# A change to a kernel

A Trainium2 kernel in raw Bass. Each change is traced through the code before it is run; then its result is given, and at the end why.

## The inputs

From the reference program:

~~~python
kernel_name = 'mk_adaln_attn_ffn_d1_seqx_r4_ac83b5'
~~~

The reference program's inputs, by name, type and shape:

~~~text
x: float32 [2, 1024, 256]
cond_8: float32 [2, 8]
L0_cond_W_base: float32 [256, 256]
L0_cond_b_base: float32 [256]
L0_cond_As: float32 [8, 16, 256]
L0_cond_Bs: float32 [8, 256, 16]
L0_attn_in_proj_w: float32 [1024, 256]
L0_attn_out_proj_w: float32 [256, 512]
L0_attn_conv_w_f: float32 [512, 4]
L0_attn_conv_b_f: float32 [512]
L0_attn_x_proj_w_f: float32 [48, 512]
L0_attn_dt_proj_w_f: float32 [512, 16]
L0_attn_dt_proj_b_f: float32 [512]
L0_attn_A_log_f: float32 [512, 16]
L0_attn_D_f: float32 [512]
L0_attn_conv_w_r: float32 [512, 4]
L0_attn_conv_b_r: float32 [512]
L0_attn_x_proj_w_r: float32 [48, 512]
L0_attn_dt_proj_w_r: float32 [512, 16]
L0_attn_dt_proj_b_r: float32 [512]
L0_attn_A_log_r: float32 [512, 16]
L0_attn_D_r: float32 [512]
L0_cond2_weight: float32 [8, 256, 256]
L0_cond2_mask: float32 [256, 256]
L0_cond2_bias: float32 [256]
L0_ffn_Wg: float32 [256, 8]
L0_ffn_bg: float32 [8]
L0_ffn_W1: float32 [8, 256, 1024]
L0_ffn_W2: float32 [8, 1024, 256]
L0_ffn_W3: float32 [8, 256, 1024]
~~~

## The kernel

This version passes the check below. Parts that the changes do not touch are left out, as marked.

~~~python
from contextlib import ExitStack
import numpy as np
import concourse.bass as bass
from concourse import mybir
F = mybir.dt.float32
I32 = mybir.dt.int32
U32 = mybir.dt.uint32
ALU = mybir.AluOpType
ACT = mybir.ActivationFunctionType
AX = mybir.AxisListType
NB, T, C = 2, 1024, 256
DI, NS, RK, KC = 512, 16, 16, 4
XD = RK + 2 * NS
E, H = 8, 1024
NTT = NB * T // 128
NT = (2 * NB * T + E * 127) // 128
PAD = KC - 1
NQ, NA = 2 * NB, 2 * NTT
FLIP, STRIDE = 6, 3
# ... lines 20 to 27 stand in the diff
           at(1, 22): (1, 1, 0), at(1, 36): (1, 1, 1), at(1, 42): (2, 0, 0), at(2, 1): (2, 0, 1),
           at(2, 18): (2, 1, 0), at(2, 33): (2, 1, 1), at(2, 46): (3, 0, 0), at(2, 59): (3, 0, 1),
           at(3, 8): (3, 1, 0), at(3, 27): (3, 1, 1)}
CONV_SLOTS = {1: (24, 26, 30, 32, 38, 40, 44, 46),
              2: (at(1, 10), at(1, 12), at(1, 16), at(1, 18), at(1, 24), at(1, 26), at(1, 30), at(1, 32)),
              3: (at(1, 59), at(1, 61), at(2, 21), at(2, 23), at(2, 27), at(2, 29), at(2, 36), at(2, 38))}
CONV_AT = {9 + 2 * m_: (0, m_, 1) for m_ in range(4)}
CONV_AT |= {i: (q_, g // 2, g % 2) for q_, slots in CONV_SLOTS.items() for g, i in enumerate(slots)}
XD_AT = {19: (0, 1), 50: (1, 0), 52: (1, 1), at(1, 38): (2, 0), at(1, 40): (2, 1), at(2, 42): (3, 0), at(2, 44): (3, 1)}
AHEAD = 8
KEEP_AT = {i + AHEAD + 1: q_ for i, (q_, h_) in XD_AT.items() if h_}
# ... lines 39 to 46 left out
YG_AT = {g + 3: x for g, x in GATE_AT.items() if g + 3 < NU}
XT_AT = {at(1, 56): (0, 1), at(2, 15): (0, 0), at(3, 42): (1, 1), at(3, 55): (1, 0)}
XT_NO = {(0, 1): 2, (0, 0): 3, (1, 1): 4, (1, 0): 5}
OUT_AT = {at(1, 55): (0, 1, 0), at(1, 56): (0, 1, 1), at(2, 14): (0, 0, 0), at(2, 15): (0, 0, 1),
          at(3, 41): (1, 1, 0), at(3, 42): (1, 1, 1)}
TILE_AT = {at(2, 49): (0, 4), at(2, 53): (0, 5), at(2, 62): (0, 6), at(3, 2): (0, 7),
           at(3, 11): (0, 0), at(3, 15): (0, 1), at(3, 19): (0, 2), at(3, 23): (0, 3),
           at(3, 46): (1, 4), at(3, 50): (1, 5), at(3, 54): (1, 6), at(3, 58): (1, 7)}
TILES = list(TILE_AT.values()) + [(1, i) for i in range(4)]
TILE_NO = {x: k for k, x in enumerate(TILES)}
def flipped(i):
    return i >= 16 and i % 16 >= FLIP and (i % 16 - FLIP) % STRIDE == 0
def flips(i):
# ... lines 60 to 65 stand in the diff
def turned(q, th):
    return not (q == NQ - 1 and th)
ROUTE = ["ed", "idx", "oh", "mm", "dn", "rc", "wt", "cs", "cf", "pa0", "sh", "pa1", "tl", "tend", "tst", "cmp", "pa2",
         "pt", "posf", "posi", "hi", "lo", "hif", "lof", "hit", "rhs", "hot0", "hot1", "hot2", "hot3",
         "tok", "inv", "tokf", "des0", "des1", "des"]
RT = {name: k + 1 for k, name in enumerate(ROUTE)}
def build(nc, d, out):
    ctx = ExitStack()
    with ctx:
        def sb(name, shape, dt=F):
            return ctx.enter_context(nc.sbuf_tensor(name, shape, dt))
        def sem(name):
            return ctx.enter_context(nc.semaphore("s_" + name))
# ... lines 79 to 83 left out
                v = self.tensor[:, self.at:self.at + n]
                self.at += n
                if len(shape) == 1:
                    return v
                names = [f"d{i}" for i in range(len(shape))]
                return v.rearrange(f"p ({' '.join(names)}) -> p {' '.join(names)}", **dict(zip(names[1:], shape[1:])))
        Y = [ctx.enter_context(nc.psum_tensor(f"ps_y{j}", [128, TH], F)) for j in range(2)]
        DU = ctx.enter_context(nc.psum_tensor("ps_du", [128, TH], F))
        U = ctx.enter_context(nc.psum_tensor("ps_u", [128, TH], F))
        DE = [ctx.enter_context(nc.psum_tensor(f"ps_de{k}", [128, TH], F)) for k in range(2)]
        P2 = [ctx.enter_context(nc.psum_tensor(f"ps{i}", [128, 512], F)) for i in range(2)]
# ... lines 95 to 101 stand in the diff
        xc = [am.view(4, T) for _ in range(2)]
        dt, ya = am.view(KD, TH), am.view(4, T)
        sc1, cdiag = am.view(2, TH), am.view(2, 4, 128)
        ring = am.view(NR, 2, 2, TH)
        hh, hc = am.view(NH, 2, TH), am.view(NP, 2, TH)
# ... lines 107 to 112 stand in the diff
        xd, rows = xd[0:XD, :], xd[64:65, 0:128 + C + E]
        first = Arena(ring.rearrange("p a b n t -> p (a b n t)"))
        asm, bst, bss, wbT = first.view(C), first.view(C), first.view(NB, C), first.view(2, C)
        ident = sb("ident", [128, 128])
        wrep = sb("wrep", [128, NB])
        wmT = sb("wmT", [128, NB, 2, C])
        bb = sb("bb", [128, 2])
        ipT = sb("ipT", [128, 2, 2 * DI])
        opT = sb("opT", [128, 4, C])
        cw = sb("cw", [128, 2, 4, KC])
        cb = sb("cb", [128, 2, 4])
        xpT = sb("xpT", [128, 2, 4, XD])
        dtT = sb("dtT", [RK, 2, DI])
        dtb = sb("dtb", [128, 2, 4])
        An = sb("An", [128, 2, 4, NS])
        wg = sb("wg", [128, 2, E])
# ... lines 129 to 135 stand in the diff
        mi = sb("mi", [128, NTT, E], U32)
        warmed = sb("warmed", [128, 1])
        ones_r, bias2, bgr = rows[:, 0:128], rows[:, 128:128 + C], rows[:, 128 + C:128 + C + E]
        rv = Arena(wmT[:, :, :, :].rearrange("p b k o -> p (b k o)"))
        iot, triu, ones, lane, tile_no, ids, dump, first_not = (
            rv.view(NTT, E), rv.view(128), rv.view(128), rv.view(128), rv.view(NT), rv.view(NA), rv.view(1), rv.view(E, NTT))
        HB = [slice(0, 512), slice(512, 1024)]
        QUARTERS = [slice(k * 128, k * 128 + 128) for k in range(4)]
        af = Arena(arena)
        w1, w3 = af.view(NW, 2, H), af.view(NW, 2, H)
        w2 = af.view(NW, 8, C)
# ... lines 147 to 170 left out
        l_ring = [sem(f"l_ring{k}") for k in range(NR)]
        l_st = [sem(f"l_st{k}") for k in range(2 + 4)]
        l_lx = [sem(f"l_lx{k}") for k in range(4)]
        l_w13 = [sem(f"l_w13_{k}") for k in range(NW)]
        l_w2 = [sem(f"l_w2_{k}") for k in range(NW)]
# ... lines 176 to 182 left out
        ac_cv0, dv_cv, ac_xc, ac_sp, ac_se, ac_ln, gp_dt = (
            sem(n) for n in ("cv0", "cv", "xc", "sp", "se", "ln", "dt"))
        ac_dA, dv_du, gp_du, dv_u, gp_u, dv_sA, dv_sB, ac_hl, gp_hc, pe_y = (
# ... lines 186 to 193 left out
        pe_dT, pe_bT, ac_uT, pe_u1, pe_u0, ac_kept = (sem(n) for n in ("dT", "bT", "uT", "pu1", "pu0", "kept"))
# ... lines 195 to 201 left out
        def unit(i):
            q, s = divmod(i, SL)
            return q, s // 32, s // 16 % 2, s % 16
        def width_at(q, th, m):
            return (8 * q + 4 * th + m) % KD
# ... lines 207 to 211 left out
        def own(i):
            return i % 32 in OWN
        def owned(i):
            return i // 32 * len(OWN) + sum(k <= i % 32 for k in OWN)
        def cols_of(q, th):
            return slice(th * TH, th * TH + TH) if q % 2 == 0 else slice(T - th * TH - TH, T - th * TH)
        def nth_sum(q, th, m):
            return 8 * q + 4 * th + m + 1
        def has_x(e, q, m, h):
            if q == 0 and h == 0:
                e.wait_ge(ac_xc, m + 1)
# ... lines 223 to 229 stand in the diff
            e.wait_ge(full[p], k)
            return p
        def is_read(e, name):
            p, k = place[name]
            e.wait_ge(freed[p], k)
        blk = ctx.enter_context(nc.Block())
        @blk.tensor
        def _(e):
            def take(name, banks):
                p = min(banks, key=lambda c: taken[c])
                taken[p] = len(place) + 1
# ... lines 241 to 265 left out
            def x_rows(q, h, banks, ks=(0, 1, 2, 3)):
                if ks[0] == 0:
                    take(("xd", q, h), banks)
                p = place["xd", q, h][0]
                for k in ks:
                    has_x(e, q, k, h)
                    t = e.matmul(PS[p][0:XD, :], xpT[:, q % 2, k, :], xc[q % 2][:, k, HB[h]], start=(k == 0),
                                 stop=(k == 3))
                if ks[-1] == 3:
                    t.then_inc(full[p], 1)
            def conv(q, m, h, ks, banks):
                if ks[0] == 0:
# ... lines 278 to 280 left out
                    take(("cv", q, m, h), banks)
                p = place["cv", q, m, h][0]
                for k in ks:
                    f = (2 * PAD - k if q % 2 else k) + h * 512
                    t = e.matmul(PS[p][:, :], cdiag[:, m % 2, k, :], xp[:, m, f:f + 512], start=(k == 0),
                                 stop=(k == KC - 1))
                if ks[-1] == KC - 1:
                    t.then_inc(full[p], 1)
            def step_width(q, th, m, banks):
                is_free(("xd", q, th))
                p = take(("dt", q, th, m), banks)
                e.matmul(PS[p][:, :], dtT[:, q % 2, m * 128:m * 128 + 128], xd[0:RK, HB[th]], start=True,
# ... lines 293 to 310 left out
            def out_block(b, h, mo, banks, ks=(0, 1, 2, 3)):
                if ks[0] == 0:
                    take(("o", b, h, mo), banks)
                p = place["o", b, h, mo][0]
                for k in ks:
# ... lines 316 to 321 left out
                if ks[-1] == 3:
# ... lines 323 to 343 left out
            def tile_T(b, i, banks):
                sX = tile_buffers(b, i)[1]
                e.wait_ge(ac_X, TILE_NO[b, i] + 1)
# ... lines 347 to 350 left out
            def tile_lg(b, i):
                sT, p = tile_buffers(b, i)[3], place["XT", b, i][0]
                e.wait_ge(ac_XT, TILE_NO[b, i] + 1)
# ... lines 354 to 356 left out
            def turn_back(i):
                qe, the, pre, _ = unit(i - 16)
# ... lines 359 to 370 left out
            def first_sum(i, j):
                q, th, pr, n = unit(i)
                m = 2 * pr + j
                if i >= 16:
                    qe, the, pre, _ = unit(i - 16)
# ... lines 376 to 388 left out
            def add(i):
                q, th, pr, n = unit(i)
                if n == 0 and i >= 16 and turned(*unit(i - 16)[:2]):
                    turn_back(i)
                for j in range(2):
                    m = 2 * pr + j
# ... lines 395 to 400 left out
                if i == NU - 1:
                    e.matmul(Y[1][:, :], ident[:, :], hc[:, i % NP, 1, :], start=False, stop=True).then_inc(pe_last, 1)
                    e.wait_ge(dv_hc, owned(i))
                    e.matmul(Y[0][:, :], ident[:, :], hc[:, i % NP, 0, :], start=False, stop=True).then_inc(pe_y, 1)
                    return
                if own(i):
                    e.wait_ge(dv_hc, owned(i))
                for j in range(2):
                    t = add_blocks(q, th, j, hc[:, i % NP, j, :], n == 15)
                t.then_inc(pe_y, 1)
            e.wait_ge(gp_dz, 1)
            for _ in range(5):
                e.matmul(PS[7][:, 0:C], xp[:, 0, PAD:PAD + 128], xp[:, 0, PAD:PAD + C], start=True, stop=True)
# ... lines 414 to 443 left out
            def side_work(i):
                side = both_side
                for w in range(2):
                    if i - w in STEP_AT:
                        q, th, pr = STEP_AT[i - w]
                        step_width(q, th, 2 * pr + w, side)
                if i in CONV_AT:
                    conv(*CONV_AT[i], (0, 1), side)
                if i - 1 in CONV_AT:
                    conv(*CONV_AT[i - 1], (2, 3), side)
                if i in XD_AT:
                    x_rows(*XD_AT[i], side, (0, 1))
                if i - 1 in XD_AT:
                    x_rows(*XD_AT[i - 1], side, (2, 3))
                if i in X1_AT:
                    x1(*X1_AT[i], side)
                if i in IN_AT:
                    in_proj(*IN_AT[i], side)
                if i in GATE_AT:
                    gate(*GATE_AT[i], side)
                if i in LATE_AT:
                    gate(1, 0, LATE_AT[i], side)
                if i in OUT_AT:
                    out_block(*OUT_AT[i], side, (0, 1))
                if i - 1 in OUT_AT:
                    out_block(*OUT_AT[i - 1], side, (2, 3))
                if i in TILE_AT:
                    tile(*TILE_AT[i], side)
                if i - 2 in TILE_AT:
                    tile_T(*TILE_AT[i - 2], side)
                if i - 4 in TILE_AT:
                    tile_lg(*TILE_AT[i - 4])
                if i == NU - 2:
                    out_block(1, 0, 0, side, (0, 1))
# ... lines 478 to 486 left out
            def turn_inputs(i):
                g, j = DU_AT[i]
                e.wait_ge(gp_du, g + 1)
                e.wait_ge(dv_sA, i - 1)
                for part in QUARTERS:
                    t = e.transpose(DE[i % 2][:, part], duA[:, j, part], ident[:, :])
                t.then_inc(pe_dT, 1)
            def turn_rows(i):
                q, h = ROWS_AT[i]
                is_free(("xd", q, h))
                e.wait_ge(dv_sA, i - 1)
# ... lines 498 to 509 stand in the diff
                for k in range(4):
# ... lines 511 to 524 stand in the diff
                    add(i - LAG)
            for mo in range(2):
                last_out(mo, 3, False)
            for mo in range(2):
                last_out(mo, 2, True)
            e.wait_ge(dv_sA, NU)
            e.wait_ge(dv_sB, NU)
            e.wait_ge(dv_hc, owned(NU - 1))
            for h2 in range(2):
                for c in range(2):
                    take(("xT2", h2, c), [2 * h2 + 2 + c])
            for h2 in range(2):
# ... lines 537 to 584 left out
            def gu(i, c):
                e.wait_ge(ac_xT, i + 1)
                e.wait_ge(l_w13[i % NW], 32 * (i // NW + 1))
                for w, o in ((w1, c), (w3, 2 + c)):
# ... lines 589 to 592 left out
                    for j in range(4):
                        for k in range(2):
                            f = c * 512 + j * 128
                            t = e.matmul(PS[o][:, j * 128:j * 128 + 128], w[:, i % NW, k, f:f + 128],
                                         xsT[:, i % 2, k, :], start=(k == 0), stop=(k == 1))
                    t.then_inc(pe_gu, 1)
            def yy(i):
                e.wait_ge(l_w2[i % NW], 16 * (i // NW + 1))
                if i:
                    e.wait_ge(ac_yo, i)
                for k in range(8):
                    if k % 4 == 0:
                        e.wait_ge(dv_hm, 2 * i + k // 4 + 1)
                    t = e.matmul(PS[7][:, 0:C], hT[:, i % 2, k, :], w2[:, i % NW, k, :], start=(k == 0), stop=(k == 7))
# ... lines 607 to 617 left out
        def _(e):
# ... lines 619 to 623 left out
            def x1(b, h):
                for m in range(2):
                    p = is_full(e, ("x1", b, m, h))
                    if m == 0:
                        is_full(e, ("x1", b, 1, h))
                    e.activation(X[b][:, m, HB[h]], PS[p][:, :], ACT.Identity, bias=bb[:, m:m + 1]).then_inc(freed[p], 1)
            def in_proj(b, m, h):
                p = is_full(e, ("in", b, m, h))
                if b:
                    for half in range(2):
                        is_full(e, ("cv", 1, m, half))
                e.activation(xp[:, m, PAD + h * 512:PAD + h * 512 + 512], PS[p][:, :], ACT.Copy).then_inc(freed[p], 1)
# ... lines 636 to 642 left out
            def silu(q, m, h):
                p = is_full(e, ("cv", q, m, h))
# ... lines 645 to 652 left out
            def x_rows(q, h):
                p = is_full(e, ("xd", q, h))
                if q:
                    e.wait_ge(l_bc, 16 * q + 16)
                    for m in range(4):
                        is_full(e, ("dt", q - 1, 1, m))
                    e.wait_ge(pe_bT, 2 * q)
                e.activation(xd[:, HB[h]], PS[p][0:XD, :], ACT.Copy).then_inc(freed[p], 1)
            def step_width(q, th, m):
                k = 8 * q + 4 * th + m
                if k >= KD:
                    e.wait_ge(ac_dA, 16 * ((k - KD) // 2) + 16)
                    e.wait_ge(dv_du, 1)
                    e.wait_ge(gp_du, (k - KD) // 2 + 1)
                p = is_full(e, ("dt", q, th, m))
# ... lines 668 to 672 left out
            def step_exp(q, th, pr):
                logs_too()
                for j in range(2):
                    is_read(e, ("dt", q, th, 2 * pr + j))
# ... lines 677 to 680 left out
                    e.activation(sc1[:, j, :], sc1[:, j, :], ACT.Ln, bias=1.0).then_inc(ac_ln, 1)
            def step_ln(q, th, pr):
                logs_too()
                for j in range(2):
                    k = 8 * q + 4 * th + 2 * pr + j
                    e.wait_ge(ac_se, k + 1)
                    e.activation(sc1[:, j, :], sc1[:, j, :], ACT.Ln, bias=1.0).then_inc(ac_ln, 1)
            def gate(b, h, m):
                p = is_full(e, ("z", b, h, m))
                loaded[0] = "silu"
                if (b, h) == (1, 0):
# ... lines 692 to 727 stand in the diff
                if n == 0 and i:
# ... lines 729 to 746 stand in the diff
                q, th, pr, n = unit(i)
                e.wait_ge(pe_y, i + 1)
                if q == 0 and th == 0:
                    is_full(e, ("wb", NB - 1))
                elif q == 2:
                    for mo in range(2):
                        is_full(e, ("o", 0, 0, mo))
                for j in range(2):
                    e.activation(ya[:, 2 * pr + j, cols_of(q, th)], Y[j][:, :], ACT.Copy).then_inc(ac_yT, 1)
            def evac(i):
                q, th, pr, n = unit(i)
                for j in range(2):
                    e.wait_ge(pe_back, nth_sum(q, th, 2 * pr + j))
                    e.activation(ya[:, 2 * pr + j, cols_of(q, th)], Y[j][:, ::-1], ACT.Copy).then_inc(ac_ev, 1)
# ... lines 761 to 767 stand in the diff
                st, sX, sB, sT = tile_buffers(b, i)
                p = is_full(e, ("XT", b, i))
                if st < 2 and TILE_NO[b, i] >= 2:
                    e.wait_ge(pe_lg, TILE_NO[b, i] - 1)
                e.activation(sT, PS[p][:, 0:C], ACT.Copy).then_inc(ac_XT, 1)
            e.wait_ge(gp_pad, 1)
            e.activation(warmed[:, :], xp[:, 0, 0:1], ACT.Silu)
            e.wait_ge(l_x0, WX)
            for m in range(2):
                is_full(e, ("x1", 0, m, 0))
            p = place["x1", 0, 0, 0][0]
# ... lines 779 to 787 left out
            e.activation(An[:, :, :, :], An[:, :, :, :], ACT.Exp).then_inc(ac_A, 1)
            for m in range(2):
                step_width(0, 0, m)
            step_exp(0, 0, 0)
            first_ln()
            e.wait_ge(dv_An, 1)
            for i in range(NU):
                if i == EV + 15:
                    evac_turned(15)
                decay(i)
                if i == EV + 15:
# ... lines 799 to 808 stand in the diff
                for w in range(2):
                    if i - 2 - w in STEP_AT:
                        q, th, pr = STEP_AT[i - 2 - w]
                        step_width(q, th, 2 * pr + w)
                if i - 4 in STEP_AT:
                    step_exp(*STEP_AT[i - 4])
                if i - 5 in STEP_AT:
                    step_ln(*STEP_AT[i - 5])
                if i - 3 in CONV_AT and CONV_AT[i - 3][2]:
                    q, m, h = CONV_AT[i - 3]
                    if q:
# ... lines 820 to 838 left out
            for h2 in range(2):
                p = is_full(e, ("xT2", h2, 0))
# ... lines 841 to 844 left out
            for i in range(4):
                p = is_full(e, ("x2", 1, i))
                e.activation(lx[:, i, :], PS[p][:, :], ACT.Copy).then_inc(freed[p], 1)
            e.wait_ge(dv_rt, RT["hit"])
            wp = wt.rearrange("p s a -> p (s a)")
            for c in range(NA):
                t = e.activation(rhs[:, c, 1, :], hit[:, c, :], ACT.Copy, scale=wp[:, c:c + 1])
                if c % 8 == 7:
                    t.then_inc(ac_rw, 1)
            def xT(i):
# ... lines 855 to 857 left out
                e.activation(xsT[:, i % 2, :, :].rearrange("p k t -> p (k t)"), PS[4][:, 0:C], ACT.Copy).then_inc(ac_xT, 1)
# ... lines 859 to 863 left out
            def y_out(i):
# ... lines 865 to 867 left out
                e.activation(yo[:, i % 3, :], PS[7][:, 0:C], ACT.Copy).then_inc(ac_yo, 1)
# ... lines 869 to 878 left out
        def _(e):
# ... lines 880 to 887 left out
            def second_weights(b):
                p = is_full(e, ("wb", b))
# ... lines 890 to 893 left out
                has_x(e, 0, 0, 0)
                e.tensor_tensor(DU[:, :], dt[:, 0, :], xc[0][:, 0, HB[0]], ALU.mult).then_inc(dv_du, 1)
            def u(i):
                turn = i // 2
                if i < 16:
                    e.wait_ge(dv_du, 1)
                else:
                    e.wait_ge(ac_dc, i // 16)
                if i:
                    e.wait_ge(dv_sB, i)
                if i and own(i - 1):
# ... lines 905 to 911 stand in the diff
                    e.wait_ge(pe_u1, flips(i))
                elif i == 0:
                    e.wait_ge(gp_u0, 1)
                else:
                    e.wait_ge(gp_u, i // 2 + 1)
                if th:
                    e.wait_ge(ac_hl, 32 * q + i % 32 + 1)
                h = hh[:, i % NH, :, :]
# ... lines 920 to 925 stand in the diff
                    e.wait_ge(dv_u, plain(i))
                e.tensor_tensor_scan(U[:, :] if own(i) else h[:, 0, :], h[:, 0, :], U[:, :],
                                     hlast[:, 2 * pr, n:n + 1] if th else 0.0, ALU.mult, ALU.add).then_inc(dv_sB, 1)
            def own_product(i):
                q, th, pr, n = unit(i)
                turn = i // 2
                e.wait_ge(dv_sB, i + 1)
                if th == 0:
                    e.tensor_copy(hlast[:, 2 * pr, n:n + 1], U[:, TH - 1:TH]).then_inc(dv_hl, 1)
                if i >= NP:
                    e.wait_ge(pe_y, i - NP + 1)
                e.tensor_tensor(hc[:, i % NP, 0, :], U[:, :], ring[:, turn % NR, 1, i % 2, :], ALU.mult).then_inc(dv_hc, 1)
            def gated(b, h, m):
                p = place["z", b, h, m][0]
                e.wait_ge(ac_z, GATES.index((b, h, m)) + 1)
                e.wait_ge(ac_ev, nth_sum(2 * b + 1, 1 - h, m))
                e.tensor_tensor(ya[:, m, HB[h]], ya[:, m, HB[h]], PS[p][:, :], ALU.mult).then_inc(freed[p], 1)
            def last_gated(m):
                if m == 3:
                    e.wait_ge(pe_last, 1)
                else:
                    e.wait_ge(pe_y, at(3, 32 + 16 * (m // 2) + 16))
                is_read(e, ("z", 1, 0, m))
                e.tensor_tensor(ya[:, m, HB[0]], Y[m % 2][:, ::-1], zl[m], ALU.mult).then_inc(dv_lg, 1)
            def out_block(b, h, mo):
                p = is_full(e, ("o", b, h, mo))
                e.wait_ge(l_x, 16 * XT_NO[b, h])
                e.tensor_tensor(X[b][:, mo, HB[h]], PS[p][:, :], X[b][:, mo, HB[h]], ALU.add).then_inc(freed[p], 1)
            def tile(b, i):
                st, sX, sB, sT = tile_buffers(b, i)
                p = place["x2", b, i][0]
                e.wait_ge(ac_X, TILE_NO[b, i] + 1)
                if st < 2 and TILE_NO[b, i] >= 2:
                    e.wait_ge(l_st[st], 32 * (TILE_NO[b, i] // 2))
                e.tensor_tensor(sB, PS[p][:, C:2 * C], sX, ALU.add).then_inc(freed[p], 1)
            def tile_top(b, i):
                tt = b * TPB + i
                p = place["XT", b, i][0]
                e.wait_ge(pe_lg, TILE_NO[b, i] + 1)
                e.max(mx[:, tt, :], PS[p][:, 0:E]).then_inc(dv_mx, 1)
                e.wait_ge(dv_mx, TILE_NO[b, i] + 1)
# ... lines 967 to 989 left out
            p = is_full(e, ("x1", 0, 1, 0))
# ... lines 991 to 995 left out
            e.tensor_scalar(An[:, :, :, :], An[:, :, :, :], -1.0, None, ALU.mult).then_inc(dv_An, 1)
            e.wait_ge(ac_sp, 1)
            e.wait_ge(ac_ln, 2)
            e.tensor_tensor(dt[:, 0, :], dt[:, 0, :], sc1[:, 0, :], ALU.add).then_inc(dv_dt, 1)
            for p in range(2, 4):
                if early_turns[p]:
                    e.wait_ge(freed[p], early_turns[p])
            for i in range(NU):
                if i == 0:
                    first_du()
                if not flipped(i):
# ... lines 1007 to 1013 stand in the diff
            for m in (3, 2):
                last_gated(m)
            for mo in range(2):
                out_block(1, 0, mo)
            e.wait_ge(l_late, WL)
            for h2 in range(2):
                p = is_full(e, ("xT2", h2, 1))
                e.tensor_scalar(sTt[1][:, h2 * C:h2 * C + C], PS[p][:, 0:C], b2c[:, 1:2], None,
                                ALU.add).then_inc(freed[p], 1)
            for i in range(4):
                p = is_full(e, ("lg", i))
                e.max(mx[:, TPB + i, :], PS[p][:, 0:E]).then_inc(dv_mx, 1)
                e.wait_ge(dv_mx, TILE_NO[1, i] + 1)
                e.max_index(mi[:, TPB + i, :], mx[:, TPB + i, :], PS[p][:, 0:E]).then_inc(freed[p], 1)
            def after(name):
                e.wait_ge(dv_rt, RT[name])
            def column(v, n):
                return v.rearrange("p (a o) -> p a o", o=1).to_broadcast([128, NA, n])
            for i in range(4, TPB):
                is_read(e, ("XT", 1, i))
            for i in range(4):
                is_read(e, ("lg", i))
            e.tensor_tensor(ed, mx[:, :, 1], mx[:, :, 0], ALU.subtract).then_inc(dv_rt, 1)
            e.tensor_copy(idxf, mi[:, :, 0:2]).then_inc(dv_rt, 1)
            after("idx")
            e.wait_ge(l_rc, 16)
            e.tensor_tensor(oh, iot.rearrange("p (o a) e -> p o a e", o=1).to_broadcast([128, 2, NTT, E]),
                            idxf.rearrange("p a (s o) -> p s a o", o=1).to_broadcast([128, 2, NTT, E]),
                            ALU.is_equal).then_inc(dv_rt, 1)
            after("oh")
            e.tensor_tensor(mm.rearrange("p e a -> p a e"), oh[:, 0, :, :], oh[:, 1, :, :], ALU.add).then_inc(dv_rt, 1)
            e.wait_ge(ac_ex, 1)
            e.tensor_scalar(dn, ed, 1.0, None, ALU.add).then_inc(dv_rt, 1)
            after("dn")
            e.reciprocal(wt[:, 0, :], dn).then_inc(dv_rt, 1)
            after("rc")
            e.tensor_tensor(wt[:, 1, :], ed, wt[:, 0, :], ALU.mult).then_inc(dv_rt, 1)
# ... lines 1051 to 1126 left out
        def _(e):
# ... lines 1128 to 1131 left out
            def du(g):
                q, th, pr, n = unit(16 * g)
                k = width_at(q, th, 2 * pr)
                width_is_whole(e, 8 * q + 4 * th + 2 * pr)
                for j in range(2):
                    has_x(e, q, 2 * pr + j, th)
                e.wait_ge(gp_u, 8 * g)
                if g >= 2:
                    e.wait_ge(pe_dT, 2 * (g - 1))
                    e.wait_ge(ac_dc, g - 1)
                e.tensor_tensor(duA, dt[:, k:k + 2, :], xc[q % 2][:, 2 * pr:2 * pr + 2, HB[th]], ALU.mult).then_inc(gp_du, 1)
            def u(turn):
                e.wait_ge(gp_du, turn // 8 + 1)
                e.wait_ge(l_ring[turn % NR], 32 * (turn // NR + 1))
                if turn == 0:
                    for j, done in enumerate((gp_u0, gp_u)):
                        e.tensor_tensor(hh[:, j, 1, :], duA[:, 1, :], ring[:, 0, 0, j, :], ALU.mult).then_inc(done, 1)
                    return
                ws = [w for w in range(2) if not flipped(2 * turn + w)]
                kept = [k for k in (2 * turn + w - NH for w in ws) if k >= 0 and k % SL < 32]
                if kept:
                    e.wait_ge(ac_hl, 32 * (kept[-1] // SL) + kept[-1] % SL + 1)
                for w in ws:
                    if 2 * turn + w >= NH:
                        e.wait_ge(gp_hc, 2 * turn + w - NH + 1)
                at_ = [(2 * turn + w) % NH for w in ws]
                if len(ws) == 1:
                    e.tensor_tensor(hh[:, at_[0], 1, :], duA[:, 1, :], ring[:, turn % NR, 0, ws[0], :],
                                    ALU.mult).then_inc(gp_u, 1)
                    return
                to = hh[:, at_[0]:at_[0] + 2, 1, :] if at_[0] < at_[1] else hh[:, at_[0]::-at_[0], 1, :]
                e.tensor_tensor(to, duA[:, 1:2, :].to_broadcast([128, 2, TH]), ring[:, turn % NR, 0, :, :],
# ... lines 1164 to 1170 stand in the diff
                if i >= NP:
                    e.wait_ge(pe_y, i - NP + 1)
                if own(i):
                    e.tensor_tensor(hc[:, i % NP, 1, :], hh[:, i % NH, 1, :], ring[:, turn % NR, 1, i % 2, :],
                                    ALU.mult).then_inc(gp_hc, 1)
                    return
                c = ring[:, turn % NR, 1, i % 2, :].rearrange("p (o t) -> p o t", o=1).to_broadcast([128, 2, TH])
                e.tensor_tensor(hc[:, i % NP, :, :], hh[:, i % NH, :, :], c, ALU.mult).then_inc(gp_hc, 1)
            e.memset(xp[:, 0, PAD:PAD + C], 0.0).then_inc(gp_dz, 1)
            e.memset(xp[:, :, 0:PAD], 0.0)
            e.memset(xp[:, :, PAD + T:], 0.0).then_inc(gp_pad, 1)
# ... lines 1182 to 1185 left out
            def step_widths(q, th, pr):
                k = 8 * q + 4 * th + 2 * pr
                e.wait_ge(ac_sp, k + 2)
                e.wait_ge(ac_ln, k + 2)
                e.dma_start(dt[:, k % KD:k % KD + 2, :], sc1[:, :, :], accum_op=ALU.add).then_inc(l_dt, 16)
# ... lines 1191 to 1195 left out
            for i in range(NU):
                if i % 16 == 13 and i + 3 < NU:
                    du(i // 16 + 1)
                if i % 2 == 0 and i + 2 < NU:
# ... lines 1200 to 1212 left out
            for k in range(2):
                e.wait_ge(l_st[k], 32 * 6)
# ... lines 1215 to 1232 left out
            for k in range(4):
                e.wait_ge(l_st[2 + k], 16)
# ... lines 1235 to 1242 left out
        def _(e):
# ... lines 1244 to 1252 left out
            e.dma_start(out[NB * T:, :], xp[:, 0, PAD:PAD + C]).then_inc(l_dump, 16)
# ... lines 1254 to 1257 left out
            def keep_rows(q, h):
                if q == 0:
                    is_read(e, ("xd", 0, h))
                    e.dma_start(bc_dram[0][:, HB[h]], xd[RK:XD, HB[h]]).then_inc(l_bc, 16)
# ... lines 1262 to 1264 left out
                e.dma_start(bc_dram[q], xd[RK:XD, :]).then_inc(l_bc, 16)
            def ring_load(turn):
                q, th, n2 = turn // 32, turn // 16 % 2, turn % 8
                e.wait_ge(l_bc, 16 * (q + 1) + (16 if q or th else 0))
                if turn >= NR:
                    e.wait_ge(gp_hc, 2 * (turn - NR) + 2)
                    if owned(2 * (turn - NR) + 1):
                        e.wait_ge(dv_hc, owned(2 * (turn - NR) + 1))
                else:
                    e.wait_ge(dv_wm, NB)
                for w in range(2):
                    e.dma_start(ring[:, turn % NR, w, :, :],
                                bc_dram[q:q + 1, w * NS + 2 * n2:w * NS + 2 * n2 + 2, HB[th]].to_broadcast(
                                    [128, 2, TH])).then_inc(l_ring[turn % NR], 16)
            def store(b, i):
                st, sX, sB, sT = tile_buffers(b, i)
                tt = b * TPB + i
                e.wait_ge(ac_X, TILE_NO[b, i] + 1)
                e.dma_start(X_dram[tt * 128:tt * 128 + 128, :], sX).then_inc(l_st[st], 16)
                is_read(e, ("x2", b, i))
                e.dma_start(out[tt * 128:tt * 128 + 128, :], sB).then_inc(l_st[st], 16)
            def conv_diag(q, m):
                if m >= 2:
                    is_full(e, ("cv", q, m - 2, 1))
                elif q:
                    is_full(e, ("cv", q - 1, m + 2, 1))
                e.dma_start(cdiag[:, m % 2, :, :], d["cd"][q % 2, m]).then_inc(l_cd[m % 2], 16)
# ... lines 1292 to 1296 left out
            for i in range(NU + AHEAD):
                if i < NU and i % 2 == 0:
# ... lines 1299 to 1303 left out
                elif i % 16 == 8 and i < NU - 16:
# ... lines 1305 to 1315 left out
                if i in XT_AT:
                    b, h = XT_AT[i]
                    for m in range(4):
                        is_full(e, ("z", b, h, m))
# ... lines 1320 to 1329 left out
            def load_13(i, e13):
                if i >= NW:
                    e.wait_ge(pe_gu, 4 * (i - NW) + 4)
                for w, k in ((w1, "W1"), (w3, "W3")):
                    e.dma_start(w[:, i % NW, :, :], d[k][bass.ds(e13, 1)].rearrange("o p k h -> (o p) k h")).then_inc(
                        l_w13[i % NW], 16)
            def load_2(i, e13):
                if i >= NW:
                    e.wait_ge(pe_yy, i - NW + 1)
                e.dma_start(w2[:, i % NW, :, :], d["W2"][bass.ds(e13, 1)].rearrange("o p k h -> (o p) k h")).then_inc(
                    l_w2[i % NW], 16)
# ... lines 1341 to 1343 left out
            for i in range(4):
                is_read(e, ("x2", 1, i))
                e.dma_start(X_dram[T + i * 128:T + i * 128 + 128, :], lx[:, i, 0:C]).then_inc(l_lx[i], 16)
# ... lines 1347 to 1350 left out
            for i in range(4):
                e.wait_ge(gp_sB, i + 1)
                e.dma_start(out[T + i * 128:T + i * 128 + 128, :], lx[:, i, C:2 * C]).then_inc(l_st[2 + i], 16)
            load_13(2, at_2)
            load_2(2, at_2)
            for i in range(NW, NT):
# ... lines 1357 to 1360 left out
def layout(i):
# ... lines 1362 to 1365 left out
    for b in range(NB):
        o[f"xT{b}"] = ca(x[b].T.reshape(2, 128, T).transpose(1, 0, 2))
    cond = f["cond_8"]
    o["wrep"] = ca(np.repeat(cond.T, 16, axis=0))
    o["As2"] = ca(f["L0_cond_As"].reshape(128, C))
    o["BsT"] = ca(f["L0_cond_Bs"].transpose(0, 2, 1).reshape(128, C))
    o["WbT"] = ca(f["L0_cond_W_base"].T.reshape(2, 128, C).transpose(1, 0, 2))
    o["bb"] = ca(f["L0_cond_b_base"].reshape(2, 128).T)
    o["ipT"] = ca(f["L0_attn_in_proj_w"].T.reshape(2, 128, 2 * DI).transpose(1, 0, 2))
    o["opT"] = ca(f["L0_attn_out_proj_w"].T.reshape(4, 128, C).transpose(1, 0, 2))
# ... lines 1376 to 1378 left out
    o["cb"] = both("conv_b", lambda a: a.reshape(4, 128).T)
    o["xpT"] = both("x_proj_w", lambda a: a.T.reshape(4, 128, XD).transpose(1, 0, 2))
    o["dtT"] = both("dt_proj_w", lambda a: a.T)
    o["dtb"] = both("dt_proj_b", lambda a: a.reshape(4, 128).T)
    o["Al"] = both("A_log", lambda a: a.reshape(4, 128, NS).transpose(1, 0, 2))
# ... lines 1384 to 1388 left out
    o["maskT"] = ca(f["L0_cond2_mask"].T.reshape(2, 128, C).transpose(1, 0, 2).reshape(128, 512))
    o["condb"] = ca(np.broadcast_to(cond, (128, NB, E)))
    o["rows"] = np.concatenate([np.ones(128, np.float32), f["L0_cond2_bias"], f["L0_ffn_bg"]])[None, :]
    o["b2c"] = ca(f["L0_cond2_bias"].reshape(2, 128).T)
# ... lines 1393 to 1397 left out
    ids = np.tile(np.arange(NB * T, dtype=np.float32).reshape(NTT, 128).T + 1, (1, 2))
    o["rc"] = np.concatenate([
# ... lines 1400 to 1402 left out
        ids, (NB * T + 1 + lanes)[:, None],
# ... lines 1404 to 1406 left out
def kernel(**inputs):
# ... lines 1408 to 1414 left out
    out = nc.dram_tensor("out_x", (NB * T + 128, C), F, kind="ExternalOutput").ap()
# ... lines 1416 to 1418 left out
    return o[:NB * T].reshape(NB, T, C)
~~~

## The check

Each version is built for the chip and then run in the instruction-level simulator with its race detector on. The run must end, and the outputs must be finite and agree with the reference within bounds. A version can fail by a data race, a semaphore race, a deadlock, NaN or inf, wrong values, a read of memory that it has not written, or a refusal by the build. The simulator fills memory that was never written with NaN and refuses most reads of bytes that still belong to an earlier tile.

## Change 1, to the kernel above

~~~diff
--- before.py
+++ after.py
@@ -20,8 +20,8 @@
 TPB = T // 128
 SL, TH = 64, T // 2
 NU = NQ * SL
-OWN = (3, 7, 11, 15, 19, 23, 27, 31)
-NR, NH, NP, KD, LAG, EV, NW = 3, 5, 3, 6, 2, 4, 3
+OWN = (6, 9, 12, 15, 22, 25, 28, 31)
+NR, NH, NP, KD, LAG, EV, NW = 3, 5, 4, 6, 2, 4, 3
 def at(q, s):
     return q * SL + s
 STEP_AT = {3: (0, 0, 1), 22: (0, 1, 0), 36: (0, 1, 1), 54: (1, 0, 0), at(1, 3): (1, 0, 1),
@@ -60,6 +60,8 @@
     return sum(flipped(k) for k in range(i + 1))
 def plain(i):
     return i + 1 - flips(i)
+def swapped(i):
+    return i + 1 < NU and flipped(i + 1)
 NF = (15 - FLIP) // STRIDE + 1
 DU_AT = {16 * g + 1 + j: (g, j) for g in range(1, 16) for j in range(2)}
 ROWS_AT = {max(at(q_, 32 * h_), 16 * (1 - q_ - h_)) + 3: (q_, h_) for q_ in range(NQ) for h_ in range(2)}
@@ -95,7 +97,7 @@
         PS = Y + [DU, U] + DE + P2
         X_dram = nc.dram_tensor("X_scratch", (NB * T, C), F, kind="Internal").ap()
         bc_dram = nc.dram_tensor("bc_scratch", (NB * 2, 2 * NS, T), F, kind="Internal").ap()
-        arena = sb("arena", [128, 43 * T + 8 * PAD + T // 4 - 192])
+        arena = sb("arena", [128, 43 * T + 8 * PAD + T + 64])
         am = Arena(arena)
         X = [am.view(2, T) for _ in range(NB)]
         xp = am.view(4, T + 2 * PAD)
@@ -107,6 +109,7 @@
         duA, duT, uT = am.view(2, TH), am.view(4, 256), am.view(4, 256)
         bT = am.view(2, 2, 4, NF)
         zl = [xp[:, m, 0:TH] for m in range(4)]
+        held = cdiag.rearrange("p a (b k) f -> p a b (k f)", b=2)
         sTt = [xc[0][:, c, 2 * C:4 * C] for c in range(2)]
         dgw = hc.rearrange("p a j t -> p (a j t)")[:, 0:NB * E * 128].rearrange("p (k f) -> p k f", f=128)
         xd = am.view(T)
@@ -129,7 +132,7 @@
         b2c = sb("b2c", [128, 2])
         condb = sb("condb", [128, NB, E])
         wbot = sb("wbot", [128, NB, 2, C])
-        stg = sb("stg", [128, 2, 3, C])
+        stg = sb("stg", [128, 2, C])
         hlast = sb("hlast", [128, 4, NS])
         diag = sb("diag", [128, 2, 128])
         mx = sb("mx", [128, NTT, E])
@@ -223,7 +226,7 @@
             else:
                 is_read(e, ("cv", q, m, 1 - h if q % 2 else h))
         def tile_buffers(b, i):
-            return i % 2, stg[:, i % 2, 0, :], stg[:, i % 2, 1, :], stg[:, i % 2, 2, :]
+            return i % 2, held[:, i % 2, 0, :], held[:, i % 2, 1, :], stg[:, i % 2, :]
         place, turns, taken, early_turns = {}, [0] * 8, [0] * 8, []
         def is_full(e, name):
             p, k = place[name]
@@ -498,12 +501,13 @@
                 for k in range(4):
                     t = e.transpose(DE[i % 2][:, k * XD:k * XD + XD], xd[0:XD, HB[h]][:, QUARTERS[k]], ident[0:XD, 0:XD])
                 t.then_inc(pe_bT, 1)
-            def u(i):
+            def second_u(i):
                 e.wait_ge(ac_uT, flips(i))
                 e.wait_ge(dv_sA, i - 1)
                 for k in range(4):
                     t = e.transpose(DE[i % 2][:, QUARTERS[k]], uT[:, k, 128:256], ident[:, :])
                 t.then_inc(pe_u1, 1)
+            def first_u(i):
                 e.wait_ge(dv_sB, i)
                 if own(i - 1):
                     e.wait_ge(dv_hc, owned(i - 1))
@@ -511,14 +515,16 @@
                     t = e.transpose(U[:, QUARTERS[k]], uT[:, k, 0:128], ident[:, :])
                 t.then_inc(pe_u0, 1)
             for i in range(NU + LAG):
-                if i < NU:
-                    side_work(i)
                 if i + 1 in DU_AT:
                     turn_inputs(i + 1)
                 if i + 1 in ROWS_AT:
                     turn_rows(i + 1)
+                if i < NU:
+                    side_work(i)
+                if i + 1 < NU and flipped(i + 1):
+                    second_u(i + 1)
                 if i < NU and flipped(i):
-                    u(i)
+                    first_u(i)
                 if i == NU:
                     out_block(1, 0, 1, both_side, (0, 1))
                 if i >= LAG:
@@ -692,36 +698,40 @@
                     e.activation(zl[m], PS[p][:, :], ACT.Silu).then_inc(freed[p], 1)
                 else:
                     e.activation(PS[p][:, :], PS[p][:, :], ACT.Silu).then_inc(ac_z, 1)
+            def keep_turned(i):
+                if i in DU_AT:
+                    g, j = DU_AT[i]
+                    e.wait_ge(pe_dT, 2 * (g - 1) + j + 1)
+                    e.activation(duT[:, :, j * 128:j * 128 + 128], DE[i % 2].rearrange("p (k d) -> p k d", k=4),
+                                 ACT.Copy).then_inc(ac_kept, 1)
+                else:
+                    qr, h = ROWS_AT[i]
+                    e.wait_ge(pe_bT, 2 * qr + h + 1)
+                    e.activation(bT[:, qr % 2, h, :, :],
+                                 DE[i % 2][:, 0:4 * XD].rearrange("p (k r) -> p k r", k=4)[:, :, RK + FLIP:RK + NS:STRIDE],
+                                 ACT.Copy).then_inc(ac_kept, 1)
+                e.wait_ge(ac_kept, sum(k in t for t in (DU_AT, ROWS_AT) for k in range(i + 1)))
             def decay(i):
                 q, th, pr, n = unit(i)
                 if n == 0:
                     for j in range(2):
                         width_is_whole(e, 8 * q + 4 * th + 2 * pr + j)
                 logs_too()
-                if i in DU_AT:
-                    g, j = DU_AT[i]
-                    e.wait_ge(pe_dT, 2 * (g - 1) + j + 1)
-                    e.activation(duT[:, :, j * 128:j * 128 + 128], DE[i % 2].rearrange("p (k d) -> p k d", k=4),
-                                 ACT.Copy).then_inc(ac_kept, 1)
-                if i in ROWS_AT:
-                    qr, h = ROWS_AT[i]
-                    e.wait_ge(pe_bT, 2 * qr + h + 1)
-                    e.activation(bT[:, qr % 2, h, :, :],
-                                 DE[i % 2][:, 0:4 * XD].rearrange("p (k r) -> p k r", k=4)[:, :, RK + FLIP:RK + NS:STRIDE],
-                                 ACT.Copy).then_inc(ac_kept, 1)
-                if i in DU_AT or i in ROWS_AT:
-                    e.wait_ge(ac_kept, sum(k in t for t in (DU_AT, ROWS_AT) for k in range(i + 1)))
                 if i >= NH:
-                    e.wait_ge(dv_sB, i - NH + 1)
                     e.wait_ge(gp_hc, i - NH + 1)
+                    if own(i - NH):
+                        e.wait_ge(dv_sB, i - NH + 1)
                     if (i - NH) % SL < 32:
                         e.wait_ge(ac_hl, (i - NH) // SL * 32 + (i - NH) % SL + 1)
-                for j in (1, 0):
+                turning = i in DU_AT or i in ROWS_AT
+                for j in (0, 1) if turning else (1, 0):
                     m = 2 * pr + j
                     to = hh[:, i % NH, j, :]
                     if j and not flipped(i):
                         if i >= 2:
                             e.wait_ge(dv_sA, i - 1)
+                        if turning:
+                            keep_turned(i)
                         to = DE[i % 2][:, :]
                     t = e.activation(to, dt[:, width_at(q, th, m), :], ACT.Exp, scale=An[:, q % 2, m, n:n + 1])
                 t.then_inc(ac_dA, 1)
@@ -729,18 +739,17 @@
                     e.wait_ge(gp_du, i // 16 + 1)
                     e.wait_ge(dv_u, plain(i - 1))
                     e.activation(DU[:, :], duA[:, 0, :], ACT.Copy).then_inc(ac_dc, 1)
-            def u_turned(i, ks):
+            def u_turned(i):
                 q, th, pr, n = unit(i)
                 if flips(i) > 1:
                     e.wait_ge(pe_u0, flips(i) - 1)
                 f = (n - FLIP) // STRIDE
-                for k in ks:
+                for k in range(4):
                     t = e.activation(uT[:, k, :], duT[:, k, :], ACT.Copy, scale=bT[:, q % 2, th, k, f:f + 1])
-                if ks[-1] == 3:
-                    t.then_inc(ac_uT, 1)
+                t.then_inc(ac_uT, 1)
             def keep_last(i):
                 q, th, pr, n = unit(i)
-                e.wait_ge(dv_sB, i + 1)
+                e.wait_ge(dv_sA if swapped(i) else dv_sB, i + 1)
                 j = 1 if own(i) else 0
                 e.activation(hlast[:, 2 * pr + j:2 * pr + 2, n], hh[:, i % NH, j:2, TH - 1], ACT.Copy).then_inc(ac_hl, 1)
             def evac_turned(i):
@@ -761,7 +770,9 @@
             def tile(b, i):
                 st, sX, sB, sT = tile_buffers(b, i)
                 p = is_full(e, ("x2", b, i))
-                if st < 2 and TILE_NO[b, i] >= 2:
+                if TILE_NO[b, i] < 2:
+                    is_full(e, ("cv", NQ - 1, 3, 1))
+                else:
                     e.wait_ge(l_st[st], 32 * (TILE_NO[b, i] // 2))
                 e.activation(sX, PS[p][:, 0:C], ACT.Copy).then_inc(ac_X, 1)
             def tile_T(b, i):
@@ -799,10 +810,8 @@
                     evac(15)
                 if i >= 2 and unit(i - 2)[1] == 0:
                     keep_last(i - 2)
-                if i + 2 < NU and flipped(i + 2):
-                    u_turned(i + 2, (0, 1))
                 if i + 1 < NU and flipped(i + 1):
-                    u_turned(i + 1, (2, 3))
+                    u_turned(i + 1)
                 if i > EV + 15 and (i - EV) % 16 == 15 and i - EV < at(3, 32):
                     evac_turned(i - EV)
                     evac(i - EV)
@@ -905,7 +914,7 @@
                     e.wait_ge(dv_hc, owned(i - 1))
                 e.wait_ge(l_ring[turn % NR], 32 * (turn // NR + 1))
                 e.tensor_tensor(U[:, :], DU[:, :], ring[:, turn % NR, 0, i % 2, :], ALU.mult).then_inc(dv_u, 1)
-            def scans(i):
+            def second_scan(i):
                 q, th, pr, n = unit(i)
                 e.wait_ge(ac_dA, i + 1)
                 if flipped(i):
@@ -920,6 +929,12 @@
                 decay, x = (h[:, 1, :], DE[i % 2][:, :]) if flipped(i) else (DE[i % 2][:, :], h[:, 1, :])
                 e.tensor_tensor_scan(h[:, 1, :], decay, x, hlast[:, 2 * pr + 1, n:n + 1] if th else 0.0, ALU.mult,
                                      ALU.add).then_inc(dv_sA, 1)
+            def first_scan(i):
+                q, th, pr, n = unit(i)
+                h = hh[:, i % NH, :, :]
+                e.wait_ge(ac_dA, i + 1)
+                if th:
+                    e.wait_ge(ac_hl, 32 * q + i % 32 + 1)
                 if flipped(i):
                     e.wait_ge(pe_u0, flips(i))
                 else:
@@ -1007,7 +1022,12 @@
                     u(i)
                 if i == 0:
                     second_weights(0)
-                scans(i)
+                if swapped(i):
+                    first_scan(i)
+                    second_scan(i)
+                else:
+                    second_scan(i)
+                    first_scan(i)
                 if own(i):
                     own_product(i)
                 small_work(i)
@@ -1164,7 +1184,7 @@
                                 ALU.mult).then_inc(gp_u, 1)
             def product(i):
                 turn = i // 2
-                e.wait_ge(dv_sA if own(i) else dv_sB, i + 1)
+                e.wait_ge(dv_sA if own(i) or swapped(i) else dv_sB, i + 1)
                 if i == 0:
                     is_full(e, ("wb", NB - 1))
                 e.wait_ge(l_ring[turn % NR], 32 * (turn // NR + 1))
~~~

### Trace

1. Hunks in order.
- `OWN` moves to residues 6, 9, 12, 15 in each half of 32, and `NP` goes 3 to 4 (`hc` slots).
- `swapped(i)` is new.
- The arena size changes, `held` is a view over `cdiag`, and `stg` shrinks to `[128, 2, C]`. `tile_buffers` now takes sX and sB from `held`.
- PE: `u` splits into `second_u` (DE bank, `pe_u1`), issued one trip early, and `first_u` (U bank, `pe_u0`). The turns move ahead of `side_work`.
- ACT: `keep_turned` moves inside `decay`, the `dv_sB` wait becomes conditional, and `u_turned` is done in one piece. `keep_last` and `tile` get new waits.
- DVE: `scans` splits, and the order is reversed when `swapped(i)`.
- Pool: `product` waits on `dv_sA` for swapped units.

2. Space. The old arena in floats was 43·1024+24+256−192 = 43·1024+24+64. The new one is 44·1024+24+64, which is +4096 bytes. `hc` grows by 2·512 floats = 4096 bytes. Views now sum, in units of T, to X 4, xp 4 (+24), xc 8, dt 3, ya 4, sc1 1, cdiag 1, ring 6, hh 5, hc 4, duA 1, duT 1, uT 1, xd 1 = 44, plus bT 2·2·4·4 = 64. This fits exactly. `stg` goes from 1536 to 512 floats, −4096 bytes, so the partition total does not move.

3. `held` shape. `cdiag` is [128, 2, 4, 128]; with b=2, k=2, so `(k f)` is 256 contiguous floats = C. Slot a, halves 0 and 1 are sX and sB. Legal.

4. Does a tile write `cdiag` before the last convolution has read it? The last conv, (3,3,1), is issued at at(2,38) and at(2,39), using slot 1; (3,2,·) used slot 0 earlier on PE. The first tile is at at(2,49). `if TILE_NO[b, i] < 2: is_full(e, ("cv", NQ - 1, 3, 1))` covers both slots, since matmuls complete in program order. TILE_NO 0 is (0,4), slot 0; TILE_NO 1 is (0,5), slot 1. DVE writes sB only after `ac_X`. Later tiles wait `l_st[st]` for 32·(TILE_NO//2), the full count of both stores of every earlier tile in that slot, and TILE_NO parity equals i%2 throughout TILE_AT. PE's transpose of sX two tiles back is behind ACT's own `is_full` on "XT".

5. `held` now lies at about 24T to 25T of the arena, which `af` overlays in the tail. w1, w3 and w2 take 18T; the further `af` views are left out. Pool's tail waits `l_st[k]` for 32·6, all twelve tiles. Whether another engine writes a hidden view there sooner is not printed.

6. Do `OWN` and flips agree? For i ≥ 16, own units are exactly the flipped ones; swapped units are residues 5, 8, 11, 14, never own. `owned` still counts eight per 32. U after own unit 22: `first_scan(22)` writes U, `own_product` reads it, then `u(23)` waits `dv_sB` 23 and `dv_hc` owned(22). The next PE write to U is `first_u(25)`, waiting `dv_sB` 25, behind `u(23)` on DVE. `own(i - 1)` in `first_u` is never true now, and nothing is lost.

7. Does the order swap break a wait that used one scan's count to mean both?
- `product`: swapped waits `dv_sA`, the later scan; plain non-own waits `dv_sB`, the later one; own reads only hh[1], covered by `dv_sA`.
- `keep_last` chooses the later scan too; for own it waits `dv_sB`, again later.
- `u(i)` and `first_u` need only U free: `dv_sB` is the reader of U.
- DE reuse needs `dv_sA`, which is what `decay`, `second_u` and the turns use.
VectorE is strict FIFO as the Trainium skill's TensorE page puts it, and no read of one scan's output by the next is added.

8. The removed wait in `decay`: `dv_sB` at i−NH+1. Unit i writes hh[i%5,0], last read by unit i−5. For non-own, `gp_hc` at i−4 means `product(i−5)` finished after both scans. For own, Pool waits `dv_sA` only, and the scan reading hh[0] may still run; `if own(i - NH): e.wait_ge(dv_sB, i - NH + 1)` restores it.

9. DE with the moved keep. Turning units have residues 1, 2, 3 (19, 35, 67 and so on for rows), never flipped, so the `j and not flipped(i)` branch always runs `keep_turned`. Unit 17: PE transposes into DE[1] after `dv_sA` 16; ACT waits `dv_sA` 16, `pe_dT` 1, copies, waits `ac_kept`, then the Exp overwrites DE[1]. With order (0,1) the increment sits on j=1, the last. Sound.

10. `second_u(22)` is issued in PE trip 21: `dv_sA` 21 means the scan of unit 20 has left DE[0]. `ac_uT` 1 comes from ACT trip 21, after `decay(21)` and `keep_last(19)`. Can that cycle? `decay(21)` needs `gp_hc` 17 (product 16, needing `pe_y` 13 at NP=4), `dv_sA` 20, and `keep_last(19)`'s `dv_sB` 20 (`swapped(19)` is false); none needs PE beyond trip 20. In a middle trip, `u_turned(25)` waits `pe_u0` 1 from trip 22, already issued. Both uT halves have been read by then, as `pe_u1` precedes `pe_u0` on PE. At the end, `second_u(255)` is in trip 254 and `first_u(255)` in trip 255; `swapped(255)` is guarded by `i + 1 < NU`.

11. `first_u(22)` waits `dv_sB` 22, from `first_scan(21)`, which needs `ac_dA` 22, `dv_u` and no DE bank. DVE then waits in `second_scan(22)` on `pe_u1` 1, already issued. No cycle. Turns ahead of `side_work`: trip 16 waits `gp_du` 2 (issued at Pool trip 13) and `dv_sA` 16, neither behind side work 16 in the printed lines.

12. `hc` slots: `own_product` and `product` both wait `pe_y` i−NP+1, consistent with i % 4. `ring_load` waits `gp_hc` and `dv_hc` owned(2·(turn−NR)+1). For own unit 6, `gp_hc` needs `dv_sA` 7, after `u(6)` read the ring. `hlast` for own units: the DVE copy at n=6 is 32 units before its reader, with `u(7)` waiting `dv_hc` in between.

13. Weighing: no printed access is left unordered. The riskiest new access is the tile copy into `cdiag`, closed at its start by `is_full(e, ("cv", NQ - 1, 3, 1))` and on reuse by `l_st`; its tail overlap rests on omitted views. Next is the dropped `dv_sB` wait, closed by the `own(i - NH)` branch. The forecast is a pass, with a data race as the likeliest alternative.

Verdict before the run: it passes the check (chance of passing: 77 in 100).

### Result

The version failed with a data race.

~~~text
RaceCondition: Single-core race (core 0)
READ(arena) without proper synchronization with prior op WRITE(arena) that updates s_l_ring2 to 128, but this READ only waited on s_l_ring2 >= 96. The prior op is SDMA packets on HWDGE queue of SP (qSPDynamicHW) engines 0,1,2,3,4,5,6,7,8,9,10,11,12,13,14,15 (#53 on engine 0).
Prior Instruction I-15777 :  SP DMACopy out=[dt.float32@arena_set+30744:[[45144, 128], [512, 2], [1, 512]]] in=[dt.float32@bc_scratch_set+22528:[[0, 128], [1024, 2], [1, 512]]] queue=qSPDynamicHW mode=Copy oob_is_err=True cce_op=AluOpType.bypass single_packet=False ant_dge_precooked=True  update:S[s_l_ring2]+=16
Current Instruction I-10200 : DVE TensorTensor wait:S[s_y]>=19 out=[dt.float32@arena_set+38936:[[45144, 128], [1, 512]]] in=[dt.float32@ps_u_set:[[512, 128], [1, 512]], dt.float32@arena_set+30744:[[45144, 128], [1, 512]]] op=AluOpType.mult  update:S[s_dhc]++1
~~~

## Trying a fix

The reader is on DVE, increments `s_dhc` and waits `s_y` >= 19, so it is the multiply of `own_product(22)`: i - NP + 1 = 19 with NP 4. Its turn is 11, slot 11 % 3 = 2, and the load is whole at 32 * (11 // 3 + 1) = 128. DVE's last wait on that slot was 96, for turn 8. On DVE only `u(i)` waits for `l_ring`, and a flipped unit skips it. Among the old owners only residue 15 was flipped, and the even unit before it had waited for their shared turn. The new `OWN` adds residues 6 and 12, even units that open their turn, so 28 and later ones fail likewise; 9 and 15 stay covered. The reading routine must wait itself, which covers every owner.

~~~diff
--- before.py
+++ after.py
@@ -950,4 +950,5 @@
                 if i >= NP:
                     e.wait_ge(pe_y, i - NP + 1)
+                e.wait_ge(l_ring[turn % NR], 32 * (turn // NR + 1))
                 e.tensor_tensor(hc[:, i % NP, 0, :], U[:, :], ring[:, turn % NR, 1, i % 2, :], ALU.mult).then_inc(dv_hc, 1)
             def gated(b, h, m):
~~~

The wait makes unit 22 see 128 before it reads slot 2, and does the same for every even flipped owner. The next load of that slot waits for `dv_hc` owned(23), so its increments follow this wait. Turn 11's load needs only products through 17 and the owners through 15, so no cycle appears. No count or space changes. The remaining risk is a later fault, above all the omitted `af` views over `held`; a pass is likelier. Chance of passing: 76 in 100.

The patched version failed with a data race.

~~~text
RaceCondition: Single-core race (core 0)
WRITE(arena) without proper synchronization with prior op READ(arena) that updates s_l_st0 to 192, but this WRITE only waited on s_l_st0 >= 160. The prior op is SDMA packets on HWDGE queue of SP (qSPDynamicHW) engines 0,1,2,3,4,5,6,7,8,9,10,11,12,13,14,15 (#342 on engine 0).
Prior Instruction I-16553 :  SP DMACopy wait:S[s_freed7]>=64 out=[dt.float32@out_x_set+458752:[[256, 128], [1, 256]]] in=[dt.float32@arena_set+24856:[[45144, 128], [1, 256]]] queue=qSPDynamicHW mode=Copy oob_is_err=True cce_op=AluOpType.bypass single_packet=False ant_dge_precooked=True  update:S[s_l_st0]+=16
Current Instruction I-13061 : DVE TensorTensor wait:S[s_freed7]>=67 out=[dt.float32@arena_set+25024:[[45144, 128], [1, 16]]] in=[dt.float32@mx_set+1:[[128, 128], [8, 16]], dt.float32@mx_set:[[128, 128], [8, 16]]] op=AluOpType.subtract  update:S[s_rt]++1
~~~

### A second try, on top of the first

The first fault is gone; this one, which it hid, comes from the tail. The reader is the sixth `out` store from slot 0, raising `s_l_st0` to 192; rows from 458752 / 256 = 1792 are tile (1,6). It reads sB at 24856, floats 24856 to 25111. The writer is DVE's subtraction into `ed`, at 25024 to 25039, inside that range. DVE's last wait on the semaphore was 160, in `tile(1, 6)`, which covers five tiles. Before the change sB lay in `stg`, outside the arena; `held` puts it under `ed`. `freed` orders that store after DVE's add, but nothing orders `ed` after the store. DVE must wait for all six tiles, 32 * 6, in slot 0, and in slot 1, which the later routing views likely cover. Pool's same wait does not hold DVE.

~~~diff
--- before.py
+++ after.py
@@ -1055,4 +1055,6 @@
             for i in range(4):
                 is_read(e, ("lg", i))
+            for k in range(2):
+                e.wait_ge(l_st[k], 32 * 6)
             e.tensor_tensor(ed, mx[:, :, 1], mx[:, :, 0], ALU.subtract).then_inc(dv_rt, 1)
             e.tensor_copy(idxf, mi[:, :, 0:2]).then_inc(dv_rt, 1)
~~~

Each slot serves six tiles with two stores of 16, so 192 is its full count and the waits end. No printed wait of the stores needs routing, so no cycle appears. Later DVE writes follow in queue order, and ACT's `rhs` writes follow `dv_rt`. The remaining risk is an omitted view over `held` that another engine writes without going through Pool's or DVE's wait. That risk is moderate, and a pass is likelier. Chance of passing: 80 in 100.

The patched version passed the check.

The pass confirms that the two waits together clear both reported races; it was not a run on a chip. The patch cures the faults and keeps the change, but DVE's routing now waits for both slots' stores. The slot 1 wait guessed at omitted views and was not tested alone. The ring wait could also stand in `first_scan` for flipped units. Not "needs only products": turn 11's load also waits `l_bc` 16.

## Why change 1 failed

A wait serves the engine that makes it and whatever is ordered after it: `product` waits for the ring on Pool, and the DVE read in `own_product(22)` is not ordered after that wait. By the Trainium skill's DMA page, only the full count means that all the data have landed. Before the change, DVE's own `u` had already waited for the turn of every owned unit. A chip could therefore multiply by turn 8's C rows (not run).

The second fault has the mirrored rule: before an engine overwrites SBUF bytes that a DMA reads, the write must be ordered after that DMA's completion, here by a wait for its completion count, made by that engine or by something ordered before the write. Separate `stg` storage had spared the routing views that wait.

The trace in hindsight. Step 12 fell short. It examined the ring only for "own unit 6" and settled it with "after `u(6)` read the ring", which is true of that unit. Unit 6 lies in the first sixteen, where nothing is flipped, so `u(6)` exists. The step also looked mainly at when a slot may be refilled, not at whether the new rows had arrived before `own_product` read them.

Step 6 already held the key fact, that for i ≥ 16 own units are exactly the flipped ones. It even named `own_product` for unit 22, but asked only about U. Beside `if not flipped(i):` that fact would have led to the missing wait, since `u(23)` comes after the product.

Step 5 asked the right question about the tail, whether another engine writes a view over `held` before the stores are done, and left it open. The second run answered it: DVE does, with `ed`. The write to `ed` is printed, its place in the arena is not, so the doubt called for a DVE wait or a lower chance.

Step 13's "no printed access is left unordered" is false. Step 2's total holds: 45144 floats is the stride in the messages.

To carry over. When a change moves work to other loop indices, find for each read of a DMA-filled slot the wait that covers it, on that same engine or on another that the read is ordered after, and test an index where the branch holding that wait is skipped. When it moves a buffer under an overlay, find for each engine that writes the overlay what orders it after the DMAs that still read the buffer.
